# A change to a kernel

A Trainium2 kernel in raw Bass. Each change is traced through the code before it is run; then its result is given, and at the end why.

## The inputs

From the reference program:

~~~python
kernel_name = 'mk_gnn_ffn_d4_gnn_r8_38f386'
~~~

The reference program's inputs, by name, type and shape:

~~~text
x: float32 [6250, 256]
src: int32 [100000]
dst: int32 [100000]
edge_weight: float32 [100000]
L0_ffn_gate_w: float32 [256, 8]
L0_ffn_gate_b: float32 [8]
L0_ffn_w1: float32 [8, 256, 1024]
L0_ffn_b1: float32 [8, 1024]
L0_ffn_w2: float32 [8, 1024, 256]
L0_ffn_b2: float32 [8, 256]
L1_gnn_W: float32 [256, 256]
L1_gnn_a_left: float32 [8, 32]
L1_gnn_a_right: float32 [8, 32]
L1_ffn_weight: float32 [256, 256]
L1_ffn_bias: float32 [256]
L2_gnn_W: float32 [256, 256]
L2_gnn_b: float32 [256]
L2_gnn_bn_w: float32 [256]
L2_gnn_bn_b: float32 [256]
L2_ffn_gate_w: float32 [256, 8]
L2_ffn_gate_b: float32 [8]
L2_ffn_W1: float32 [8, 256, 512]
L2_ffn_b1: float32 [8, 512]
L2_ffn_W2: float32 [8, 512, 256]
L2_ffn_b2: float32 [8, 256]
L3_gnn_W_gcn: float32 [256, 64]
L3_gnn_b_gcn: float32 [64]
L3_gnn_g0: float32 [64]
L3_gnn_beta0: float32 [64]
L3_gnn_W1: float32 [64, 256]
L3_gnn_a_src1: float32 [4, 64]
L3_gnn_a_dst1: float32 [4, 64]
L3_gnn_b1: float32 [256]
L3_gnn_g1: float32 [256]
L3_gnn_beta1: float32 [256]
L3_gnn_W2: float32 [256, 256]
L3_gnn_a_src2: float32 [4, 64]
L3_gnn_a_dst2: float32 [4, 64]
L3_gnn_b2: float32 [256]
L3_gnn_g2: float32 [256]
L3_gnn_beta2: float32 [256]
L3_ffn_Wg: float32 [256, 8]
L3_ffn_bg: float32 [8]
L3_ffn_W1: float32 [8, 256, 512]
L3_ffn_b1: float32 [8, 512]
L3_ffn_W2: float32 [8, 512, 256]
L3_ffn_b2: float32 [8, 256]
~~~

## The kernel

This version passes the check below. Parts that the changes do not touch are left out, as marked.

~~~python
import numpy as np
import concourse.bass as bass
from concourse import mybir
from contextlib import ExitStack
F32 = mybir.dt.float32
BF16 = mybir.dt.bfloat16
I32 = mybir.dt.int32
ALU = mybir.AluOpType
ACT = mybir.ActivationFunctionType
AX = mybir.AxisListType
DVE, PE, ACTE = mybir.EngineType.DVE, mybir.EngineType.PE, mybir.EngineType.Activation
P = 128
# ... lines 13 to 15 left out
NP = NT * P
LAST = N_NODES - (NT - 1) * P
J = 14
CH = P * J
NC = -(-N_EDGES // CH)
EP = NC * CH
LC = N_EDGES - (NC - 1) * CH
LP, LR = divmod(LC, J)
# ... lines 24 to 26 left out
assert LR > 0 and NC <= P and NT % GROUP == 0
class Phase:
    def __init__(self, nc, name):
        self.nc, self.name, self.stack, self.sems = nc, f"{name}_{nc.next_id()}", ExitStack(), []
    def __enter__(self):
        return self
    def __exit__(self, *failed):
        self.stack.close()
        if failed[0] is None:
            self.nc.clear_and_free_semaphores(self.sems)
            self.nc.all_engine_barrier()
    def sb(self, name, shape, dt=F32):
        return self.stack.enter_context(self.nc.sbuf_tensor(f"{self.name}_{name}", shape, dt))
    def ps(self, name, shape, dt=F32):
        return self.stack.enter_context(self.nc.psum_tensor(f"{self.name}_{name}", shape, dt))
    def sem(self, name):
        self.sems.append(self.nc.alloc_semaphore(f"{self.name}_{name}"))
        return self.sems[-1]
class Chain:
    def __init__(self, eng, sem, base=0):
        self.eng, self.sem, self.base, self.n = eng, sem, base, 0
    def do(self, ins, wait=True):
        ins.then_inc(self.sem, 1)
        self.n += 1
        if wait:
            self.eng.wait_ge(self.sem, self.base + self.n)
def by_two(eng, n, body):
    with eng.Fori(0, n // 2) as i:
        body(2 * i, 0)
        body(2 * i + 1, 1)
    if n % 2:
        body(n - 1, 0)
def dram_view(ap, offset, dims):
    return bass.AP(tensor=ap.tensor, offset=offset, ap=[list(d) for d in dims])
def registers(nc, engine, values, most, waited):
    if waited:
        _, loaded = nc.values_load_multi_w_load_instructions(values, engines=(engine,), min_val=0, max_val=most)
    else:
        _, loaded = nc.values_load_multi_w_load_instructions(values, engines=(engine,), min_val=0, max_val=most,
                                                             skip_runtime_bounds_check_because="the program has made them itself, in this range")
    return loaded
class Store:
    pass
def constants(nc, g):
    with Phase(nc, "const") as ph:
        zeroed, placed, seq = ph.sem("zeroed"), ph.sem("placed"), ph.sem("seq")
        x_in, pad = ph.sem("x_in"), ph.sem("pad")
        iota_i = ph.sb("iota_i", [P, P], I32)
        with nc.Block() as block:
            @block.gpsimd
            def _(gp):
                nc.gpsimd.memset(g.slide[:, :], 0.0).then_inc(zeroed, 1)
                nc.gpsimd.memset(g.ones[:, :], 1.0).then_inc(placed, 1)
                gp.wait_ge(zeroed, 1)
                nc.gpsimd.affine_select(out=g.slide[:, :], in_=g.slide[:, :], compare_op=ALU.not_equal, fill=1.0,
                                        base=P, pattern=[[-1, 3 * P]], channel_multiplier=1).then_inc(placed, 1)
                nc.gpsimd.iota(iota_i[:, :], [[1, P]], base=0, channel_multiplier=0).then_inc(seq, 1)
            @block.vector
            def _(dv):
                nc.vector.memset(g.x[:, NT - 1, :], 0.0).then_inc(pad, 1)
                dv.wait_ge(seq, 1)
                nc.vector.tensor_copy(g.iota[:, :], iota_i[:, :]).then_inc(placed, 1)
            @block.sync
            def _(sp):
                sp.dma_start(g.x[:, 0:NT - 1, :], g.x_dram[0:(NT - 1) * P, :].rearrange("(t p) d -> p t d", p=P)).then_inc(x_in, 16)
                sp.wait_ge(pad, 1)
                sp.dma_start(g.x[0:LAST, NT - 1, :], g.x_dram[(NT - 1) * P:N_NODES, :]).then_inc(x_in, 16)
                sp.wait_ge(x_in, 32)
def edge_tables(nc, g):
    with Phase(nc, "edge") as ph:
        around = ph.sb("around", [P, NC, J + 2], I32)
        dst_i = ph.sb("dst_i", [P, NC * J], I32)
        hi_i = ph.sb("hi_i", [P, NC * J], I32)
        lo_i = ph.sb("lo_i", [P, NC * J], I32)
        hi = ph.sb("hi", [P, NC, J], BF16)
        lo = ph.sb("lo", [P, NC, J], BF16)
        iota_b = ph.sb("iota_b", [P, P], BF16)
        start = ph.sb("start", [P, NC, J])
        start_next = ph.sb("start_next", [P, NC, J])
        not_first = ph.sb("not_first", [P, NC, J])
        not_last = ph.sb("not_last", [P, NC, J])
# ... lines 108 to 135 left out
        with nc.Block() as block:
            @block.sync
            def _(sp):
# ... lines 139 to 146 left out
                sp.dma_start(g.src_idx[:, 0:full * J].rearrange("p (c j) -> p c j", j=J),
                             dram_view(src, 0, [[J, P], [CH, full], [1, J]])).then_inc(s_in, 16)
                sp.dma_start(g.src_idx[0:LP, full * J:NC * J], dram_view(src, e0, [[J, LP], [1, J]])).then_inc(s_in, 16)
                sp.dma_start(g.src_idx[LP:LP + 1, full * J:full * J + LR], dram_view(src, e0 + LP * J, [[J, 1], [1, LR]])).then_inc(s_in, 16)
# ... lines 151 to 155 left out
            def _(gp):
                nc.gpsimd.memset(g.src_idx[:, :], 0).then_inc(no_src, 1)
# ... lines 158 to 246 left out
                    nc.tensor.transpose(p_rs[:, a, :], resets[:, a, :], g.ident[:, :]).then_inc(rs_done, 1)
                pe.wait_ge(ops, 1)
                nc.tensor.matmul(p_deg[:, :], zero_b[:, 0:NT], zero_b[:, :], start=True, stop=False, skip_group_check=True)
                def count(c, s):
                    pe.wait_ge(hot, 2 * (c + 1))
                    for j in range(J):
                        last = nc.tensor.matmul(p_deg[:, :], hot_hi[:, s, j, :], hot_lo[:, s, j, :], start=False, stop=False, skip_group_check=True)
                    last.then_inc(hot_free, 1)
                by_two(pe, NC, count)
                nc.tensor.matmul(p_deg[:, :], zero_b[:, 0:NT], zero_b[:, :], start=False, stop=True, skip_group_check=True).then_inc(deg_done, 1)
                pe.wait_ge(deg_ready, 1)
                pe.wait_ge(tri_ready, 2)
                nc.tensor.matmul(p_off[:, :], tri[:, :], first[:, P - 1:P], start=True, stop=True).then_inc(off_done, 1)
                pe.wait_ge(deg_ready, 2)
                nc.tensor.transpose(p_t[:, 0, :], deg[:, :], g.ident[0:NT, 0:NT]).then_inc(t_done, 1)
                nc.tensor.transpose(p_t[:, 1, :], first[:, :], g.ident[0:NT, 0:NT]).then_inc(t_done, 1)
def setup(nc, a, out):
    g = Store()
    nc.keep = ExitStack()
    sb = lambda n, s, d=F32: nc.keep.enter_context(nc.sbuf_tensor(n, s, d))
    dr = lambda n, s, d=F32: nc.dram_tensor(n, s, d, kind="Internal").ap()
    g.a, g.out = a, out
    g.x_dram, g.src_dram, g.dst_dram = a["x"], a["src"], a["dst"]
    g.slide, g.ones, g.iota = sb("slide", [P, 3 * P]), sb("ones", [P, P]), sb("iota", [P, P])
    g.ident = g.slide[:, P:2 * P]
    g.x = sb("x", [P, NT, D])
    g.src_idx = sb("src_idx", [P, NC * J], I32)
    g.near = sb("near", [P, NC * J])
    g.fwd_reset, g.bwd_reset, g.fwd_block, g.bwd_block = (
        sb(n, [P, NC * J], BF16) for n in ("fwd_reset", "bwd_reset", "fwd_block", "bwd_block"))
    g.chunk_info, g.further_from = sb("chunk_info", [1, NC + 1, INFO], I32), sb("further_from", [1, NC], I32)
    g.deg, g.no_edges, g.first_edge = sb("deg", [P, NT]), sb("no_edges", [P, NT]), sb("first_edge", [P, NT], I32)
    g.rstd, g.shift = sb("rstd", [P, NT]), sb("shift", [P, NT])
    g.agg_wide = sb("agg", [P, NT + 1, D + 16])
    g.agg = g.agg_wide[:, 0:NT, :]
    g.table = dr("table", [NP, D + 8])
    g.inject8, g.inject4 = dr("inject8", [EP, 16]), dr("inject4", [EP, 8])
    g.resets_dram = dr("resets_dram", [NC, 2, P])
# ... lines 285 to 290 stand in the diff
        self.stats = ph.sb("n_stats", [P, NT, 6])
        self.mean, self.var, self.std, self.gap, self.eps = (ph.sb(n, [P, NT]) for n in ("n_mean", "n_var", "n_std", "n_gap", "n_eps"))
        self.measured, self.ops, self.rooted = ph.sem("n_measured"), ph.sem("n_ops"), ph.sem("n_rooted")
    def tile(self, i):
        one = bass.ds(i, 1)
        flat = lambda t: t.rearrange("p a d -> p (a d)")
        self.nc.vector.bn_stats(flat(self.stats[:, one, :]), flat(self.g.x[:, one, :])).then_inc(self.measured, 1)
    def vector(self, dv):
        V, g = self.nc.vector, self.g
        stats, mean, var, std, gap = (t[:, :] if len(t.shape) == 2 else t for t in (self.stats, self.mean, self.var, self.std, self.gap))
        ch = Chain(dv, self.ops)
        ch.do(V.memset(self.eps[:, :], LN_EPS))
        dv.wait_ge(self.measured, NT)
        ch.do(V.tensor_tensor(mean, stats[:, :, 1], stats[:, :, 4], ALU.add))
        ch.do(V.tensor_tensor(gap, stats[:, :, 1], stats[:, :, 4], ALU.subtract))
        ch.do(V.tensor_scalar(mean, mean, 0.5, None, ALU.mult))
        ch.do(V.tensor_tensor(var, stats[:, :, 2], stats[:, :, 5], ALU.add))
        ch.do(V.scalar_tensor_tensor(out=gap, in0=gap, scalar=0.25, in1=gap, op0=ALU.mult, op1=ALU.mult))
        ch.do(V.scalar_tensor_tensor(out=var, in0=var, scalar=1.0 / D, in1=gap, op0=ALU.mult, op1=ALU.add))
        dv.wait_ge(self.rooted, 1)
        ch.do(V.reciprocal(g.rstd[:, :], std))
        ch.do(V.scalar_tensor_tensor(out=g.shift[:, :], in0=mean, scalar=-1.0, in1=g.rstd[:, :], op0=ALU.mult, op1=ALU.mult))
    def scalar(self, ac):
        ac.wait_ge(self.ops, 7)
        self.nc.scalar.activation(self.std[:, :], self.var[:, :], ACT.Sqrt, bias=self.eps[:, 0:1]).then_inc(self.rooted, 1)
def layernorm_stats(nc, g):
    with Phase(nc, "ln") as ph:
        norms = Norms(nc, g, ph)
        with nc.Block() as block:
            @block.vector
            def _(dv):
                with dv.Fori(0, NT // GROUP) as i:
                    for u in range(GROUP):
                        norms.tile(GROUP * i + u)
                norms.vector(dv)
            @block.scalar
            def _(ac):
                norms.scalar(ac)
# ... lines 329 to 383 left out
def gat_table(nc, g, name, w, a_left, a_right, heads, din, out_in, table, inject, from_x):
    H, C, KB = heads, D // heads, -(-din // P)
    kp = min(din, P)
    cols = D + 3 * H
    with Phase(nc, name) as ph:
# ... lines 389 to 406 left out
        NG = NT // GROUP
# ... lines 408 to 414 left out
        rows = P if out_in else kp
        with nc.Block() as block:
            @block.sync
            def _(sp):
                sp.dma_start(w_in[0:rows, 0:OB, :], w.rearrange("(b p) n -> p b n", p=rows)).then_inc(loaded, 16)
# ... lines 420 to 422 left out
                def store(n, s):
                    sp.wait_ge(prod.taken, GROUP * n + GROUP + 2)
                    sp.dma_start(table[bass.ds(n * GROUP * P, GROUP * P), :].rearrange("(t p) d -> p t d", p=P), row[:, s, :, 0:D + H]).then_inc(stored[s], 16)
# ... lines 426 to 429 left out
            def _(gp):
                nc.gpsimd.iota(who[:, :, :], [[P, 2], [-C, H]], base=0, channel_multiplier=1).then_inc(seq, 1)
                def scatter(n, s):
# ... lines 433 to 436 left out
                    for u in range(GROUP):
                        gp.wait_ge(prod.taken, GROUP * n + u + 3)
                        gp.nop(nofuse=True)
                        gp.indirect_dma_start(inject, bass.IndirectOffsetOnAxis(idx[:, s, u:u + 1], 0), row[:, s, u, D + H:D + 3 * H], None,
# ... lines 441 to 484 left out
                prod.scalar(ac)
            @block.tensor
            def _(pe):
                pe.wait_ge(loaded, 5 * 16)
                for a in range(OB):
                    for b in range(2):
                        nc.tensor.transpose(p_w[:, 2 * a + b, 0:rows], w_in[0:rows, a, b * P:(b + 1) * P], g.ident[0:rows, 0:rows]).then_inc(wt, 1)
                pe.wait_ge(weights, 2)
                w_oi = w_in if out_in else w_tr
                for ib in range(KB):
                    for ob in range(2):
                        last = nc.tensor.matmul(p_a[0:kp, ib, :], w_oi[:, ob, ib * kp:(ib + 1) * kp], blockdiag[:, ob, :], start=(ob == 0), stop=(ob == 1))
                    last.then_inc(wa, 1)
                pe.wait_ge(weights, 3)
                prod.tensor(pe, rhs)
ATT = ("sides", "left", "forward", "carry_old", "carry", "blocked", "old", "merged", "backward", "carry_back", "blocked_back", "maximum",
       "z_left", "z_self", "z_maximum", "z_old", "fifth", "leaky", "leaky_max", "less", "less_old", "clamped")
HALF = J // 2
SPLIT = 3
def gather_pass(nc, g, name, table, width, heads=0, inject=None, begun=False):
    H = heads
    C = D // H if H else 0
    W = width + 2 * H
    HJ, Q = H * J, 2 * H
    n_att = len(ATT)
    step = {n: k + 1 for k, n in enumerate(ATT)}
    with Phase(nc, name) as ph:
        rows = ph.sb("rows", [P, R, J, W])
        hot = ph.sb("hot", [P, J, P])
        more_hot, more_near = ph.sb("more_hot", [P, 2, P]), ph.sb("more_near", [P, J])
        win = ph.sb("win", [P, W])
        moved = ph.sb("moved", [P, 2, 2 * P])
        base = ph.sb("base", [P, NT + 1])
        base_i = ph.sb("base_i", [P, NT + 1], I32)
        bank = lambda n: ph.ps(n, [P, 512])
        p_win = bank("p_win")
        p_out = [bank(f"p_out{k}") for k in range(2)]
        seq, setup_v, squared, halves, used, copied, placed, shifted, added = (
            ph.sem(n) for n in ("seq", "setup_v", "squared", "halves", "used", "copied", "placed", "shifted", "added"))
        more_near_ready, more_parts, more_used, more_copied, more_shifted, more_added = (
            ph.sem(n) for n in ("more_near_ready", "more_parts", "more_used", "more_copied", "more_shifted", "more_added"))
        got = [ph.sem(f"got{s}") for s in range(R)]
        if H:
            inj = ph.sb("inj", [P, R, J, Q])
            reset = ph.sb("reset", [Q, R, 2, P])
            a, b, m = ph.sb("a", [P, Q, J]), ph.sb("b", [P, H, J]), ph.sb("m", [P, H, J])
            fifth, z_top = ph.sb("fifth", [P, 3 * HJ + H]), ph.sb("z_top", [P, HJ + H])
            e = fifth[:, 0:2 * HJ + H]
            old = ph.sb("old", [1, H])
            carry = ph.sb("carry", [Q, R, P + 1])
            back = ph.sb("back", [H, P + 1])
            resets_f, resets_b = ph.sb("resets_f", [P, Q, J]), ph.sb("resets_b", [P, H, J])
            fold, minus = ph.sb("fold", [1, H]), ph.sb("minus", [1, H])
            p_turn, p_f, p_w, p_v, p_z = (bank(n) for n in ("p_turn", "p_f", "p_w", "p_v", "p_z"))
            p_1, p_3, p_2, p_4 = p_turn[0:Q, 0:P], p_turn[0:H, P:2 * P], p_turn[:, 2 * P:2 * P + Q], p_turn[:, 2 * P + Q:2 * P + Q + H]
            flat_v, flat_a = p_v[:, 0:Q * J], p_v[:, Q * J:2 * Q * J]
            v, most = (t.rearrange("p (q j) -> p q j", q=Q) for t in (flat_v, flat_a))
            z = p_z[:, 0:3 * HJ + H]
            weight = p_w[:, 0:HJ].rearrange("p (j h) -> p j h", h=H)
            att, weighed, turned, exped, factor, scaled, spread = (
                ph.sem(n) for n in ("att", "weighed", "turned", "exped", "factor", "scaled", "spread"))
            side = [ph.sem(f"side{s}") for s in range(R)]
        def turns(eng, body):
            for c in range(R):
                body(c, c)
            with eng.Fori(1, NC // R - 1) as i:
                for s in range(R):
                    body(R * i + s, s)
            for c in range(NC - R, NC):
                body(c, c % R)
        assert NC % R == 0 and J % 2 == 0
        first_of = lambda c: isinstance(c, int) and c == 0
        last_of = lambda c: isinstance(c, int) and c == NC - 1
        def info(engine, c, k, n):
            return registers(nc, engine, g.chunk_info[0:1, bass.ds(c, 1), k:k + n].rearrange("p a k -> p (a k)"), NT - 1 if engine == DVE else P, waited=False)
        def earlier(engine, c):
            return registers(nc, engine, g.further_from[0:1, bass.ds(c, 1)], NT - 1, waited=True)[0]
        with nc.Block() as block:
            @block.sync
            def _(sp):
                def load(c, s):
                    sp.dma_start(inj[:, s, :, :], inject[bass.ds(c * CH, CH), :].rearrange("(p j) q -> p j q", j=J)).then_inc(side[s], 16)
                    sp.dma_start(reset[:, s, :, :].rearrange("q a p -> q (a p)"),
                                 g.resets_dram[bass.ds(c, 1), :, :].rearrange("c a p -> c (a p)").to_broadcast([Q, 2 * P])).then_inc(side[s], 16)
                if H:
                    for s in range(R):
                        load(s, s)
                    with sp.Fori(0, NC // R - 1) as i:
                        for s in range(R):
                            sp.wait_ge(used, 2 * (R * i + s) + 4)
                            load(R * i + R + s, s)
# ... lines 576 to 580 stand in the diff
                    if c >= R:
# ... lines 582 to 590 stand in the diff
                once = Chain(dv, setup_v)
                dv.wait_ge(seq, 1)
                once.do(V.tensor_copy(base[:, :], base_i[:, :]))
                once.do(V.memset(g.agg_wide[:, NT if begun else 0:, 0:W], 0.0))
                V.sem_inc(added, 2)
                V.sem_inc(more_added, 1)
                if H:
                    V.sem_inc(scaled, 2)
                    once.do(V.memset(p_z[:, :], 0.0))
                    once.do(V.memset(carry[:, R - 1, P:P + 1], -BIG))
                    once.do(V.memset(back[:, P:P + 1], -BIG))
                    once.do(V.memset(minus[:, :], -1.0))
                grid = lambda t, n: t.rearrange("p (q j) -> p q j", q=n)
                def attention(c, s):
                    n = Chain(dv, att, c * n_att)
                    def do(what, ins):
                        assert ATT[n.n] == what
                        n.do(ins)
                    edges = bass.ds(c * J, J)
                    over = lambda t, q: t[:, edges].unsqueeze(1).to_broadcast([P, q, J])
                    own = inj[:, s, :, H:Q].rearrange("p j h -> p h j")
                    left = rows[:, s, :, width:width + H].rearrange("p j h -> p h j")
                    def start():
                        dv.wait_ge(side[s], c_uses(c, s, 32))
                        do("sides", V.tensor_copy(v, inj[:, s, :, :].rearrange("p j q -> p q j")))
                        dv.wait_ge(got[s], c_uses(c, s, 16 * J))
                        do("left", V.tensor_tensor(v[:, H:Q, :], left, v[:, H:Q, :], ALU.max))
                        dv.wait_ge(spread, 2 * c + 2)
                        do("forward", V.tensor_tensor_scan(a[:, :, :].rearrange("p q j -> p (q j)"), resets_f[:, :, :].rearrange("p q j -> p (q j)"), flat_v, -BIG, ALU.add, ALU.max))
                        do("carry_old", V.tensor_copy(carry[:, s, 0:1], carry[:, (s - 1) % R, P:P + 1]))
                    def carried():
                        dv.wait_ge(turned, 4 * c + 1)
                        do("carry", V.tensor_tensor_scan(carry[:, s, 1:P + 1], reset[:, s, 0, :], p_1, carry[:, s, 0:1], ALU.add, ALU.max))
                    def backward():
                        dv.wait_ge(turned, 4 * c + 2)
                        do("blocked", V.tensor_tensor(v, over(g.fwd_block, Q), p_2.unsqueeze(2).to_broadcast([P, Q, J]), ALU.add))
                        do("old", V.tensor_copy(old[0:1, :], p_2[0:1, H:Q]))
                        do("merged", V.tensor_tensor(most, a[:, :, :], v, ALU.max))
                        do("backward", V.tensor_tensor_scan(b[:, :, :].rearrange("p q j -> p (q j)")[:, ::-1], resets_b[:, :, :].rearrange("p q j -> p (q j)")[:, ::-1],
                                                            flat_a[:, HJ:2 * HJ][:, ::-1], -BIG, ALU.add, ALU.max))
                    def carried_back():
                        dv.wait_ge(turned, 4 * c + 3)
                        do("carry_back", V.tensor_tensor_scan(back[:, 0:P][:, ::-1], reset[0:H, s, 1, ::-1], p_3[:, ::-1], -BIG, ALU.add, ALU.max))
                    def exponents():
                        dv.wait_ge(turned, 4 * c + 4)
                        do("blocked_back", V.tensor_tensor(v[:, 0:H, :], over(g.bwd_block, H), p_4.unsqueeze(2).to_broadcast([P, H, J]), ALU.add))
                        do("maximum", V.tensor_tensor(m[:, :, :], b[:, :, :], v[:, 0:H, :], ALU.max))
                        do("z_left", V.tensor_tensor(grid(z[:, 0:HJ], H), most[:, 0:H, :], left, ALU.add))
                        do("z_self", V.tensor_tensor(grid(z[:, HJ:2 * HJ], H), most[:, 0:H, :], own, ALU.add))
                        do("z_maximum", V.tensor_tensor(z[:, 2 * HJ:3 * HJ], flat_a[:, 0:HJ], m[:, :, :].rearrange("p q j -> p (q j)"), ALU.add))
                        do("z_old", V.tensor_tensor(z[0:1, 3 * HJ:], most[0:1, 0:H, 0], old[0:1, :], ALU.add))
                        if not first_of(c):
                            dv.wait_ge(exped, 3 * c)
                        do("fifth", V.tensor_scalar(fifth[:, :], z, 0.2, None, ALU.mult))
                        do("leaky", V.tensor_tensor(z[:, 0:2 * HJ], z[:, 0:2 * HJ], fifth[:, 0:2 * HJ], ALU.max))
                        do("leaky_max", V.tensor_tensor(z_top[:, :], z[:, 2 * HJ:], fifth[:, 2 * HJ:], ALU.max))
                        do("less", V.tensor_tensor(grid(e[:, 0:2 * HJ], 2), grid(z[:, 0:2 * HJ], 2), z_top[:, 0:HJ].unsqueeze(1).to_broadcast([P, 2, HJ]), ALU.subtract))
                        do("less_old", V.tensor_tensor(e[0:1, 2 * HJ:], z_top[0:1, HJ:], grid(z_top[0:1, 0:HJ], H)[:, :, 0], ALU.subtract))
                        do("clamped", V.tensor_scalar(e[0:1, 2 * HJ:], e[0:1, 2 * HJ:], 0.0, None, ALU.min))
                    return start, carried, backward, carried_back, exponents
                def weighted(c, s, half):
                    dv.wait_ge(exped, 3 * c + 3)
                    js = slice(half * HALF, (half + 1) * HALF)
                    x = rows[:, s, js, 0:width].rearrange("p j (h c) -> p j h c", h=H)
                    V.tensor_tensor(x, x, weight[:, js, :].unsqueeze(3).to_broadcast([P, HALF, H, C]), ALU.mult).then_inc(weighed, 1)
                def add(c, tile):
# ... lines 657 to 668 left out
                def further(c, tile, more):
                    dv.nop(nofuse=True)
                    with dv.If(0 < more):
                        before = earlier(DVE, c)
                        with dv.Fori(0, more) as r:
                            k = nc.s_assert_within(tile + 1 + r, 1, NT - 1, skip_runtime_bounds_check_because="the loop ends at the chunk's last tile")
# ... lines 675 to 689 left out
                def turn(c, s):
                    nxt = (s + 1) % R
# ... lines 692 to 722 left out
            def _(ac):
# ... lines 724 to 731 left out
                def place(c, s):
# ... lines 733 to 735 left out
                    at, = info(ACTE, c, 3, 1)
                    nc.scalar.activation(moved[:, s % 2, :], g.slide[:, bass.ds(at, 2 * P)], ACT.Identity).then_inc(placed, 1)
# ... lines 738 to 742 left out
                def exps(c, s):
# ... lines 744 to 749 left out
                    nc.scalar.activation(rows[:, s, :, width:W].rearrange("p j (b h) -> p b h j", b=2), by_edge, ACT.Exp).then_inc(exped, 1)
# ... lines 751 to 755 left out
                def turn(c, s):
                    hots(c, 1)
                    if not last_of(c):
# ... lines 759 to 762 left out
                        if H:
                            exps(c + 1, (s + 1) % R)
# ... lines 765 to 774 left out
            def _(pe):
# ... lines 776 to 791 left out
                def further(c, s, more):
                    pe.nop(nofuse=True)
                    with pe.If(0 < more):
                        if H:
                            pe.wait_ge(weighed, 2 * c + 2)
                        if not first_of(c):
                            pe.wait_ge(copied, c)
                            pe.wait_ge(added, 2 * c + 2)
                        before = earlier(PE, c)
                        with pe.Fori(0, more) as r:
                            q = before + r
                            pe.wait_ge(more_added, 2 * q + 1)
                            for part in range(HALF):
                                pe.wait_ge(more_parts, HALF * q + part + 1)
                                for u in range(2):
                                    j = 2 * part + u
                                    last = nc.tensor.matmul(p_win[:, 0:W], more_hot[:, u, :], rows[:, s, j, :], start=(j == 0), stop=(j == J - 1))
                                last.then_inc(more_used, 1)
                            pe.wait_ge(more_copied, q + 1)
                            shift(s).then_inc(more_shifted, 1)
                            pe.wait_ge(more_added, 2 * q + 3)
                def sums(c, s, j0, j1):
                    for j in range(j0, j1):
                        if j % HALF == 0:
                            pe.wait_ge(halves, 2 * c + j // HALF + 1)
                            if H:
                                pe.wait_ge(weighed, 2 * c + j // HALF + 1)
                        last = nc.tensor.matmul(p_win[:, 0:W], hot[:, j, :], rows[:, s, j, :], start=(j == 0), stop=(j == J - 1))
                        if j % HALF == HALF - 1:
                            last.then_inc(used, 1)
                def turn(c, s):
                    nxt = (s + 1) % R
                    pe.nop(nofuse=True)
                    more, = info(PE, c, 2, 1)
                    pe.wait_ge(placed, c + 1)
                    t = (lambda k: turn_of(c + 1, nxt, k)) if H and not last_of(c) else (lambda k: None)
                    if H:
                        pe.wait_ge(exped, 3 * c + 1)
                        pe.wait_ge(scaled, 2 * c + 2)
                        nc.tensor.matmul(p_f[:, 0:H], g.ones[0:1, :], g.ones[0:1, 0:H], start=True, stop=False)
                        nc.tensor.matmul(p_f[:, 0:H], moved[0:1, s % 2, 0:P], minus[0:1, :], start=False, stop=False)
                        nc.tensor.matmul(p_f[:, 0:H], moved[0:1, s % 2, 0:P], fold[0:1, :], start=False, stop=True).then_inc(factor, 1)
                    else:
                        pe.wait_ge(got[s], c_uses(c, s, 16 * J))
                    t(0)
                    if not first_of(c):
                        shift_before(c, s)
                    t(1)
                    further(c, s, more)
                    pe.nop(nofuse=True)
                    if not first_of(c):
                        pe.wait_ge(copied, c)
                    sums(c, s, 0, SPLIT)
                    t(2)
                    sums(c, s, SPLIT, HALF)
                    t(3)
                    sums(c, s, HALF, J)
                if H:
                    for k in range(4):
                        turn_of(0, 0, k)
                turns(pe, turn)
                shift_before(NC, NC)
def c_uses(c, s, n):
    return n * (c // R + 1) if isinstance(c, int) else n * ((c - s) // R + 1)
def gat_finish(nc, g, name, table, heads, eps):
    H, C = heads, D // heads
    with Phase(nc, name) as ph:
        own = ph.sb("own", [P, 2, GROUP, D])
        total, inv = ph.sb("total", [P, NT, H]), ph.sb("inv", [P, NT, H])
        seq = ph.sem("seq")
        prod, mixed, scaled = ph.sem("prod"), ph.sem("mixed"), ph.sem("scaled")
        loaded = [ph.sem(f"loaded{s}") for s in range(2)]
        with nc.Block() as block:
            @block.sync
            def _(sp):
                for n in range(NT // GROUP):
                    if n >= 2:
                        sp.wait_ge(mixed, n - 1)
                    sp.dma_start(own[:, n % 2, :, :], table[n * GROUP * P:(n + 1) * GROUP * P, 0:D].rearrange("(t p) d -> p t d", p=P)).then_inc(loaded[n % 2], 16)
            @block.vector
            def _(dv):
                ch = Chain(dv, seq)
                weights, selfs = g.agg[:, :, D:D + H], g.agg[:, :, D + H:D + 2 * H]
                ch.do(nc.vector.tensor_tensor(selfs, selfs, g.no_edges[:, :].unsqueeze(2).to_broadcast([P, NT, H]), ALU.add))
# ... lines 876 to 954 left out
def ln_rows(nc, g, name, table):
    with Phase(nc, name) as ph:
        made, stored = ph.sem("made"), ph.sem("stored")
        with nc.Block() as block:
# ... lines 959 to 963 left out
            def _(sp):
                for n in range(NT // GROUP):
                    sp.wait_ge(made, GROUP * (n + 1))
                    sp.dma_start(table[n * GROUP * P:(n + 1) * GROUP * P, :].rearrange("(t p) d -> p t d", p=P), g.agg[:, n * GROUP:(n + 1) * GROUP, 0:D]).then_inc(stored, 16)
# ... lines 968 to 970 left out
QW = QT * P
class TableWeights:
    def __init__(self, nc, g, ph, w, a_left, a_right, heads, KB, kp):
        self.nc, self.g, self.w, self.sides, self.H, self.KB, self.kp = nc, g, w, (a_left, a_right), heads, KB, kp
        H = heads
# ... lines 976 to 1010 left out
        V, H, kp = self.nc.vector, self.H, self.kp
# ... lines 1012 to 1026 left out
        V, H, kp = self.nc.vector, self.H, self.kp
# ... lines 1028 to 1030 left out
def turned_norm(nc, g, name, kind, bias, gamma, beta, elu=False, heads=0, own_table=None, w=None, table_of=None, table=None, inject=None):
    BN_EPS, NB = 1e-5, 3
# ... lines 1033 to 1035 left out
    H = heads
    C = D // H if H else 0
    into_x = table is None
    tiles = lambda q: range(q * QT, min(NT, (q + 1) * QT))
    span = lambda q: slice(q * QT, min(NT, (q + 1) * QT))
    width = lambda q: P * len(tiles(q))
    cols_of = lambda q: slice(q * QW, q * QW + width(q))
    valid = lambda q: slice(q * QW, min(N_NODES, q * QW + width(q)))
    real = lambda q: min(N_NODES - q * QW, width(q))
    tail = real(NQ - 1)
    assert tail % 2 == 0 and 0 < tail <= QW
    with Phase(nc, name) as ph:
# ... lines 1048 to 1065 left out
        if lin:
            w_in, wt, at = ph.sb("w_in", [P, 2, D]), ph.sb("wt", [P, 2, D]), ph.sb("at", [P, 2, 2, QW])
# ... lines 1068 to 1090 left out
        with nc.Block() as block:
            @block.sync
            def _(sp):
# ... lines 1094 to 1096 left out
                def own_rows(q):
# ... lines 1098 to 1100 left out
                    sp.dma_start(own[:, q % NB, 0:len(tiles(q)), :], own_table[at_row:at_row + width(q), 0:D].rearrange("(t p) d -> p t d", p=P)).then_inc(loaded[q % NB], 16)
# ... lines 1102 to 1114 left out
                if not into_x:
                    for q in range(NQ):
                        sp.wait_ge(taken, tiles(q)[-1] + 1)
                        sp.dma_start(table[q * QW:q * QW + width(q), :].rearrange("(t p) d -> p t d", p=P), row[:, q % NB, 0:len(tiles(q)), 0:D + H]).then_inc(stored[q % NB], 16)
# ... lines 1119 to 1121 left out
            def _(gp):
# ... lines 1123 to 1137 left out
                if not into_x:
                    for q in range(NQ):
                        for t in tiles(q):
                            gp.wait_ge(taken, t + 1)
                            gp.indirect_dma_start(inject, bass.IndirectOffsetOnAxis(g.first_edge[:, t:t + 1], 0), row[:, q % NB, t - q * QT, D + H:D + 3 * H], None,
# ... lines 1143 to 1146 left out
            def _(pe):
# ... lines 1148 to 1158 left out
                def multiply(q):
# ... lines 1160 to 1162 left out
                    for ob in range(2):
                        for k in range(2):
                            last = mm(p_o[q % 2][ob][:, 0:width(q)], wt[:, k, ob * P:(ob + 1) * P], at[:, q % 2, k, 0:width(q)], start=(k == 0), stop=(k == 1))
# ... lines 1166 to 1206 left out
            def _(ac):
# ... lines 1208 to 1210 left out
                for q in range(NQ):
# ... lines 1212 to 1214 left out
                    for b in range(FB):
                        if lin:
                            last = A.activation(at[:, q % 2, b, 0:width(q)], p_t[q % 2][b][:, 0:width(q)], ACT.Identity)
                        else:
                            last = A.activation(ht[0:kp, b, cols_of(q)], p_t[q % 2][b][0:kp, 0:width(q)], ACT.Relu if gcn else ACT.Identity, bias=vec[0:kp, 0, b:b + 1])
# ... lines 1220 to 1237 left out
            def _(dv):
# ... lines 1239 to 1255 left out
                for q in range(NQ):
# ... lines 1257 to 1266 left out
                    if lin:
                        dv.wait_ge(multiplied, q + 1)
                        for b in range(2):
                            last = V.tensor_scalar(ht[:, b, cols_of(q)], p_o[q % 2][b][:, 0:width(q)], vec[:, 0, b:b + 1], None, ALU.add)
# ... lines 1271 to 1390 left out
def l3_gnn(nc, g, p):
    gcn_table(nc, g, "gcn", p["W_gcn"])
    gather_pass(nc, g, "gcnp", g.table64, 64)
    turned_norm(nc, g, "n0", "gcn", p["b_gcn"], p["g0"], p["beta0"], heads=4, w=p["W1"], table_of=(p["a_src1"], p["a_dst1"]), table=g.table4, inject=g.inject4)
    gather_pass(nc, g, "g2", g.table4, D, 4, g.inject4)
    turned_norm(nc, g, "n1", "gat", p["b1"], p["g1"], p["beta1"], elu=True, heads=4, own_table=g.table4,
                w=p["W2"], table_of=(p["a_src2"], p["a_dst2"]), table=g.table4, inject=g.inject4)
# ... lines 1398 to 1402 left out
TILES = (2 * N_NODES + E * (P - 1)) // P
# ... lines 1404 to 1430 left out
def front(nc, g, name, w, bias, top2, softmax, prefetch, room_known=None):
    K, NG = 1 + top2, NT // GROUP
    NB = 5 if top2 else NG
    with Phase(nc, name) as ph:
# ... lines 1435 to 1457 left out
        at, ind, te, tr, rem = (spare[:, end - (k + 1) * TILES:end - k * TILES] for k in range(5))
# ... lines 1459 to 1474 left out
        with nc.Block() as block:
# ... lines 1476 to 1481 left out
            def _(gp):
# ... lines 1483 to 1493 left out
                for n in range(NG):
# ... lines 1495 to 1498 left out
                    for k in range(K):
                        gp.wait_ge(put_ready, K * n + k + 1)
                        for u in range(GROUP):
                            t = n * GROUP + u
                            gp.indirect_dma_start(g.expert_rows, bass.IndirectOffsetOnAxis(put[:, k, t:t + 1], 0), row[:, n % NB, u, 0:put_w], None,
# ... lines 1504 to 1507 left out
            def _(ac):
                def normalise(t):
                    n, u = divmod(t, GROUP)
# ... lines 1511 to 1528 left out
                for t in range(NT):
# ... lines 1530 to 1532 left out
                    n, u = divmod(t, GROUP)
# ... lines 1534 to 1544 left out
            def _(pe):
                mm = nc.tensor.matmul
                def turn(t):
                    n, u = divmod(t, GROUP)
# ... lines 1549 to 1554 left out
                def multiply(t):
                    n, u = divmod(t, GROUP)
# ... lines 1557 to 1572 left out
                for t in range(NT):
# ... lines 1574 to 1576 left out
                    n, u = divmod(t, GROUP)
# ... lines 1578 to 1582 left out
            def _(dv):
# ... lines 1584 to 1652 left out
                ch.do(V.tensor_copy(at, at_i[:, :]))
                if top2:
# ... lines 1655 to 1663 left out
                    ch.do(V.tensor_scalar(tr, at, float(P), None, ALU.mult))
                    ch.do(V.tensor_scalar(rem, at, -float(P), count[:, 0:1], ALU.mult, ALU.add))
                    for e in range(1, E):
                        ch.do(V.tensor_scalar(ind, at, bases[:, e - 1:e], None, ALU.is_ge))
# ... lines 1668 to 1680 left out
                else:
                    RT = ROOM // P
                    ch.do(V.tensor_scalar(count[:, :], count[:, :], float(CAP), None, ALU.min))
                    ch.do(V.tensor_scalar(te[:, 0:RT], at[:, 0:RT], float(P), who[:, 0:1], ALU.mult, ALU.add))
# ... lines 1685 to 1699 left out
def clear_rest(eng, g, zero, sem, e):
    def write(r, rows, q, parts):
        part = rows // P * RW // parts
        assert part <= ZERO and part * parts == rows // P * RW
        region = g.expert_rows[bass.ds(r * REGION + ROOM, rows), :].rearrange("(p r) w -> p (r w)", p=P)
# ... lines 1705 to 1712 left out
class RoomWeights:
    def __init__(self, nc, own, w1, b1, w2, b2):
# ... lines 1715 to 1720 left out
        self.w_in = [nc.alloc_semaphore(f"e0_w_in{s}") for s in range(2)]
# ... lines 1722 to 1732 left out
class TileWeights:
    def __init__(self, nc, g, own, w1, b1, w2, b2):
# ... lines 1735 to 1744 left out
        self.w_in = nc.alloc_semaphore(f"{name}_w_in")
# ... lines 1746 to 1754 left out
def experts_by_room(nc, g, name, wt):
# ... lines 1756 to 1760 left out
    with Phase(nc, name) as ph:
# ... lines 1762 to 1790 left out
        with nc.Block() as block:
            @block.sync
            def _(sp):
                def rows(e):
                    sp.dma_start(xin[:, :, :], g.expert_rows[bass.ds(e * REGION, ROOM), :].rearrange("(t p) d -> p t d", p=P)).then_inc(x_in, 16)
                rows(0)
                def expert(e, s):
                    if not final(e):
# ... lines 1799 to 1802 left out
                        rows(e + 1)
# ... lines 1804 to 1848 left out
            def _(gp):
# ... lines 1850 to 1864 left out
                def expert(e, s):
# ... lines 1866 to 1871 left out
                    for t in range(RT):
                        gp.wait_ge(made, RT * e + t + 1)
                        gp.nop(nofuse=True)
                        gp.indirect_dma_start(g.back, bass.IndirectOffsetOnAxis(idx[:, s, t:t + 1], 0), y[:, t % NY, :], None,
# ... lines 1876 to 1954 left out
def experts_by_tile(nc, g, name, wt):
    F, HB = wt.F, wt.HB
    w1s, b1s, w2s, w_in = wt.w1s, wt.b1s, wt.w2s, wt.w_in
    with Phase(nc, name) as ph:
# ... lines 1959 to 1980 left out
        with nc.Block() as block:
            @block.sync
            def _(sp):
# ... lines 1984 to 1987 left out
                def load(i, s, at):
# ... lines 1989 to 1993 left out
                    sp.dma_start(xin[:, s, :], g.expert_rows[bass.ds(starts[at], P), :]).then_inc(x_in[s], 16)
# ... lines 1995 to 1997 left out
            def _(gp):
                def scatter(i, s, at):
# ... lines 2000 to 2002 left out
                    gp.indirect_dma_start(g.back, bass.IndirectOffsetOnAxis(idx[:, s:s + 1], 0), y[:, s, :], None,
# ... lines 2004 to 2008 left out
            def _(pe):
# ... lines 2010 to 2012 left out
                def turn(i, s, at):
# ... lines 2014 to 2018 left out
                def first(i, s, at):
                    pe.wait_ge(copied, i + 3)
                    pe.wait_ge(biased, i + 1)
                    for k in range(2):
                        last = nc.tensor.matmul(p_h[s % 2][:, :], xt[:, s % 2, k, :], w1s[:, of(at), k * F:(k + 1) * F].rearrange("p a f -> p (a f)"), start=(k == 0), stop=(k == 1))
                    last.then_inc(up, 1)
                def turn_hidden(i, s, at):
# ... lines 2026 to 2030 left out
                def second(i, s, at):
                    pe.wait_ge(h_copied, i + 3)
                    pe.wait_ge(made, i + 1)
                    for b in range(HB):
                        last = nc.tensor.matmul(p_y[s % 2][:, :], ht[:, s % 2, b, :], w2s[:, of(at), b * D:(b + 1) * D].rearrange("p a f -> p (a f)"), start=(b == 0), stop=(b == HB - 1))
# ... lines 2036 to 2039 left out
            def _(ac):
                nc.scalar.sem_inc(copied, 2)
                nc.scalar.sem_inc(curved, 2)
                def copy(i, s, at):
# ... lines 2044 to 2046 left out
                def curve(i, s, at):
# ... lines 2048 to 2052 left out
            def _(dv):
# ... lines 2054 to 2058 left out
                def bias(i, s, at):
                    dv.wait_ge(up, i + 3)
                    dv.wait_ge(curved, i + 1)
                    nc.vector.tensor_tensor(hb[:, s % 2, :], p_h[s % 2][:, :], b1s[:, of(at), :].rearrange("p a f -> p (a f)"), ALU.add).then_inc(biased, 1)
                def out(i, s, at):
# ... lines 2064 to 2066 left out
                    nc.vector.tensor_tensor(y[:, s, :], p_y[s % 2][:, :], b2s[:, of(at), :].rearrange("p a f -> p (a f)"), ALU.add).then_inc(made, 1)
                def copy_hidden(i, s, at):
# ... lines 2069 to 2071 left out
                def number(i, s, at):
# ... lines 2073 to 2082 left out
def combine(nc, g, name, weights, measured=False, out=None):
    K, NG, NB = len(weights), NT // GROUP, 3
    with Phase(nc, name) as ph:
# ... lines 2086 to 2088 left out
        got = [ph.sem(f"got{s}") for s in range(NB)]
        plain = weights[0] is None
        per = K * (1 if plain else GROUP)
        with nc.Block() as block:
            @block.sync
            def _(sp):
                for n in range(NG):
                    if n >= NB:
                        sp.wait_ge(used, per * (n - NB + 1))
                    for k in range(K):
                        at = k * NP + n * GROUP * P
                        sp.dma_start(row[:, n % NB, k, :, :], g.back[at:at + GROUP * P, :].rearrange("(t p) d -> p t d", p=P)).then_inc(got[n % NB], 16)
            @block.scalar
            def _(ac):
                if measured:
                    norms.scalar(ac)
                if out is not None:
                    for n in range(NG):
                        ac.wait_ge(used, per * (n + 1))
                        at, full = n * GROUP * P, GROUP if n < NG - 1 else GROUP - 1
                        ac.dma_start(out[at:at + full * P, :].rearrange("(t p) d -> p t d", p=P), g.x[:, n * GROUP:n * GROUP + full, :]).then_inc(stored, 16)
# ... lines 2110 to 2112 left out
            def _(dv):
                V = nc.vector
                done = 0
                for n in range(NG):
                    dv.wait_ge(got[n % NB], 16 * K * (n // NB + 1))
# ... lines 2118 to 2170 left out
LU = 56
# ... lines 2172 to 2180 left out
def rotations(nc, g):
    with Phase(nc, "rot") as ph:
# ... lines 2183 to 2191 left out
        back_i, back = g.src_idx, ph.sb("back", [P, TP])
        keys, key8, edge = ph.sb("keys", [P, NUNIT * LU]), ph.sb("key8", [P, 8]), ph.sb("edge", [P, NUNIT * LU], I32)
        ids, got = ph.sb("ids", [P, LU], I32), ph.sb("got", [P, LU, 4])
# ... lines 2195 to 2202 left out
        (e_w, e_turns, e_src, e_dst, e_sin, e_half, e_cos, e_in, e_early, e_event, e_plain, e_reset, e_incl, e_is, e_d1, e_pc, e_psn,
         e_alpha, e_beta, e_c, e_s, e_tmp, e_read, e_self) = (small("e_" + n) for n in (
             "w", "turns", "src", "dst", "sin", "half", "cos", "in", "early", "event", "plain", "reset", "incl", "is", "d1", "pc", "psn",
             "alpha", "beta", "c", "s", "tmp", "read", "self"))
# ... lines 2207 to 2212 left out
        before, after = ph.sb("before", [P, P]), ph.sb("after", [P, P])
# ... lines 2214 to 2246 left out
        PER_E, PER_S = 56, 28
# ... lines 2248 to 2251 left out
        with nc.Block() as block:
# ... lines 2253 to 2279 left out
            def _(gp):
# ... lines 2281 to 2296 left out
                with gp.Fori(0, n) as q:
                    gp.wait_ge(to_ready, q + 1)
                    gp.nop(nofuse=True)
                    for k in range(TB):
                        gp.indirect_dma_start(g.steps, bass.IndirectOffsetOnAxis(e_to[:, k:k + 1], 0), e_rec[:, k, :], None,
# ... lines 2302 to 2308 left out
                with gp.Fori(0, n) as i:
# ... lines 2310 to 2314 left out
                    for k in range(LU):
                        gp.indirect_dma_start(got[:, k, :], None, g.late_records, bass.IndirectOffsetOnAxis(ids[:, k:k + 1], 0)).then_inc(fetched, 16)
# ... lines 2317 to 2319 left out
            def _(dv):
# ... lines 2321 to 2523 left out
                with dv.Fori(0, units) as i:
                    dv.wait_ge(fetched, 16 * LU * (i + 1))
                    s = Chain(dv, ao, 4 * LU * i)
                    for k in range(LU):
                        one, other = f[k % 2], oh[k % 2]
                        s.do(V.tensor_scalar(one[:, :], iota[:, :], got[:, k, 2:3], got[:, k, 0:1], ALU.is_equal, ALU.mult), wait=False)
                        s.do(V.tensor_scalar(other[:, :], iota[:, :], got[:, k, 2:3], got[:, k, 1:2], ALU.is_equal, ALU.mult))
# ... lines 2531 to 2587 left out
            def _(pe):
# ... lines 2589 to 2607 left out
                with pe.Fori(0, n) as b:
                    at = PER_S * b
                    pe.wait_ge(so, at + COEFS)
# ... lines 2611 to 2615 left out
                    for k in range(LEVELS):
# ... lines 2617 to 2621 left out
                        pe.wait_ge(so, at + (T_MADE if k == 0 else LEVEL + k))
                        mm(p_t[:, 0:D], now[:, 1, :], t[:, :], start=True, stop=True).then_inc(applied, 1)
                    pe.wait_ge(so, at + LEVEL + LEVELS)
# ... lines 2625 to 2663 left out
def gnn_ffn_stack(nc, a, out):
# ... lines 2665 to 2671 left out
    gat_table(nc, g, "t1", a["L1_gnn_W"], a["L1_gnn_a_left"], a["L1_gnn_a_right"], 8, D, True, g.table, g.inject8, True)
    gather_pass(nc, g, "g1", g.table, D, 8, g.inject8)
    gat_finish(nc, g, "f1", g.table, 8, 1e-16)
# ... lines 2675 to 2698 left out
~~~

## The check

Each version is built for the chip and then run in the instruction-level simulator with its race detector on. The run must end, and the outputs must be finite and agree with the reference within bounds. A version can fail by a data race, a semaphore race, a deadlock, NaN or inf, wrong values, a read of memory that it has not written, or a refusal by the build. The simulator fills memory that was never written with NaN and refuses most reads of bytes that still belong to an earlier tile.

## Change 1, to the kernel above

~~~diff
--- before.py
+++ after.py
@@ -285,6 +285,7 @@
     g.filled = nc.alloc_semaphore("filled")
     return g
 R = 4
+UNDER_WAY = 3
 class Norms:
     def __init__(self, nc, g, ph):
         self.nc, self.g = nc, g
@@ -575,6 +576,9 @@
                             load(R * i + R + s, s)
             @block.gpsimd
             def _(gp):
+                def landed(read):
+                    chunk, j = divmod(read, J)
+                    return 16 * (J * (chunk // R) + j + 1)
                 nc.gpsimd.iota(base_i[:, :], [[P, NT + 1]], base=0, channel_multiplier=0).then_inc(seq, 1)
                 for c in range(NC):
                     s = c % R
@@ -582,9 +586,9 @@
                         gp.wait_ge(used, 2 * (c - R) + 4)
                     for j in range(J):
                         at = c * J + j
+                        if at >= UNDER_WAY:
+                            gp.wait_ge(got[(at - UNDER_WAY) // J % R], landed(at - UNDER_WAY))
                         gp.indirect_dma_start(rows[:, s, j, 0:width + H], None, table, bass.IndirectOffsetOnAxis(g.src_idx[:, at:at + 1], 0)).then_inc(got[s], 16)
-                    if H:
-                        gp.wait_ge(got[s], 16 * J * (c // R + 1))
             @block.vector
             def _(dv):
                 V = nc.vector
~~~

### Trace

1. The diff, hunk by hunk.
- Hunk 1 adds the constant `UNDER_WAY = 3`.
- Hunk 2 adds `landed(read)` in the GpSimd block of `gather_pass`. It computes a target value for the semaphores `got[s]`.
- Hunk 3 adds, before each gather `at >= 3`, a wait on `got[(at - 3) // J % R]` for `landed(at - 3)`. It removes the chunk-end wait `gp.wait_ge(got[s], 16 * J * (c // R + 1))`, which stood under `if H`. Touched: `got[0..3]`, `rows[:, s, j, :]`. No buffer, shape or bank changes.

2. Who increments `got[s]`: each `indirect_dma_start(rows[:, s, j, ...]).then_inc(got[s], 16)`. With J = 14, one chunk puts 224 on one semaphore. The printed waits of the passing code are on whole chunks: `c_uses(c, s, 16 * J)` on VectorE in `start()`, the same on TensorE when H = 0, and the removed GpSimd line.

3. The new targets by hand, J = 14, R = 4.
- at = 0, 1, 2: no wait. Three gathers are issued onto `got[0]`.
- at = 3: read 0, chunk 0, j 0, wait `got[0] >= 16`.
- at = 4: read 1, `got[0] >= 32`, gathers 0..3 issued, 64 at most.
- at = 14 (c = 1, j = 0): read 11, `got[0] >= 192`; all 14 gathers of chunk 0 are issued, 224 at most.
- at = 16: read 13, `got[0] >= 224`.
- at = 17: read 14, chunk 1, `got[1] >= 16`, gathers 14..16 issued.
- Middle, at = 59 (c = 4, j = 3): read 56, chunk 4, slot 0, 16·(14·1 + 1) = 240; issued on `got[0]`: 14 + 3 gathers, 272.
- Last, at = 14·NC − 1: read has j = 10 of chunk NC − 1, target 16·(14·(NC/4 − 1) + 11), with 13 gathers of that chunk issued.

4. Can a new wait hang? Each target counts gathers up to at − 3, all issued earlier in the same stream, and a gather needs only `g.src_idx` and `table`. The `used` wait `2 * (c - R) + 4` depends on chunk c − R being summed, whose gathers are issued chunks earlier. Every target is reachable, so no cycle forms.

5. Which increments meet the wait at at = 3? Gathers 0, 1 and 2 are in flight on `got[0]` with nothing between them, and the wait asks for 16 of 48. The Trainium skill, DMA: Bandwidth & Descriptors, states that a GpSimd DMA posts its 16 as separate +1 writes from 16 engines. It warns that with two DMAs in flight on one semaphore, the later one's early completions can fill the count meant for the earlier one, and that nothing orders DMAs across the engines. So 16 can be gather 0 whole, gather 2 whole, or a mix of all three. The same holds for every target with j < 13: up to two younger gathers on the same semaphore are under way. Only the j = 13 targets, such as 224 at at = 16, equal everything issued on that semaphore. This is a wait that different increments can meet.

6. Where is it first reached? The first printed call is `gather_pass(nc, g, "g1", g.table, D, 8, g.inject8)`, and the new wait is not under `if H`, so every call has it. It occurs at the fourth gather of the first pass, whatever the data, after only the `iota` on that engine.

7. Do the readers of `rows` lose their ordering? VectorE waits `got[s] >= 224·(c // R + 1)`. Gathers of chunk c + 4 on that semaphore are issued only after `gp.wait_ge(used, 2 * (c - R) + 4)`; for chunk 4 that is `used >= 4`, the sums of chunk 0, which follow the reader's wait of 224 through `weighed` (H) or TensorE's own wait (H = 0). The count of 224 therefore means all fourteen gathers landed, and the reads stay ordered.

8. What went with the removed wait? It held chunk c + 1's gathers until chunk c had landed. The j = 13 waits now do that three gathers later, and the slots differ. At the end, GpSimd no longer waits for the last three gathers itself; VectorE's whole-chunk wait for chunk NC − 1 covers them before the phase closes. Lines after the gather loop, if any, are not printed. Overwrites of `rows[:, s]` remain behind the `used` wait.

9. Build: the added instructions are plain `wait_ge` with Python integers, no larger than the whole-chunk values already waited for. No new operand or memory appears.

10. Weighing: no deadlock, no unordered access to `rows`, values unchanged, since the partial waits only throttle issue and guard no data. The fault is the partial-count wait of step 5, present on every schedule, first at `got[0] >= 16` with three gathers in flight. The residual doubt is whether the detector treats same-queue gathers as completing in order. The forecast is a semaphore race in the first `gather_pass`.

Verdict before the run: it fails with a semaphore race (chance of passing: 22 in 100).

### Result

The version failed with a semaphore race.

~~~text
SemaphoreRace: Pool (I-7655) waits for semaphore $115 g1_7538_got0 >= 16, which can be met by Pool (I-7646) (incremented it to 16) and also by Pool (I-7652) (incremented it to 48): on hardware the wait may pass after either.
~~~

## Trying a fix

Step 5 already found this: Pool's wait for g1_7538_got0 >= 16 has three gathers on that semaphore in flight. The message's increments to 16 and 48 are the first and third of them. A repair can give each gather under way its own semaphore, while the readers keep their whole-chunk counts on got.

~~~diff
--- before.py
+++ after.py
@@ -526,4 +526,5 @@
             ph.sem(n) for n in ("more_near_ready", "more_parts", "more_used", "more_copied", "more_shifted", "more_added"))
         got = [ph.sem(f"got{s}") for s in range(R)]
+        flow = [ph.sem(f"flow{k}") for k in range(UNDER_WAY)]
         if H:
             inj = ph.sb("inj", [P, R, J, Q])
@@ -578,6 +579,6 @@
             def _(gp):
                 def landed(read):
-                    chunk, j = divmod(read, J)
-                    return 16 * (J * (chunk // R) + j + 1)
+                    gp.wait_ge(flow[read % UNDER_WAY], 16 * (read // UNDER_WAY + 1))
+                    nc.gpsimd.sem_inc(got[read // J % R], 16)
                 nc.gpsimd.iota(base_i[:, :], [[P, NT + 1]], base=0, channel_multiplier=0).then_inc(seq, 1)
                 for c in range(NC):
@@ -588,6 +589,8 @@
                         at = c * J + j
                         if at >= UNDER_WAY:
-                            gp.wait_ge(got[(at - UNDER_WAY) // J % R], landed(at - UNDER_WAY))
-                        gp.indirect_dma_start(rows[:, s, j, 0:width + H], None, table, bass.IndirectOffsetOnAxis(g.src_idx[:, at:at + 1], 0)).then_inc(got[s], 16)
+                            landed(at - UNDER_WAY)
+                        gp.indirect_dma_start(rows[:, s, j, 0:width + H], None, table, bass.IndirectOffsetOnAxis(g.src_idx[:, at:at + 1], 0)).then_inc(flow[at % UNDER_WAY], 16)
+                for read in range(NC * J - UNDER_WAY, NC * J):
+                    landed(read)
             @block.vector
             def _(dv):
~~~

Each flow semaphore has one gather outstanding, so every Pool wait counts all that was issued on it. Pool then raises got by 16 in order, and readers still see 224 per chunk. A chunk's last three are announced inside the next chunk, after a used wait that needs sums only three chunks back, so no cycle appears. The risks are three more semaphores, sem_inc with 16 on Pool, and left-out lines that look further ahead. Chance of passing: 85 in 100.

The patched version passed the check.

The pass confirms that one `flow` semaphore per gather under way ends the race and that raising `got` from Pool serves every reader. That cures the fault and keeps three gathers under way; the version was not run on a chip. It gives up early notice: a chunk's last three gathers are announced only inside the next chunk, behind its `used` wait where it has one (from chunk R on), and those of the last chunk after the loop. The forecast's worry about left-out lines did not come true in the check.

## Why change 1 failed

The rule is in the message and in the Trainium skill, DMA: Bandwidth & Descriptors: DMAs in flight on one semaphore can fill each other's count, so a wait for only some of them does not show which have landed. The printed `got` waits of the first kernel were safe because each asked for a whole chunk, 224 per use, and the slot's next gathers were held behind the `used` wait.

On a chip (not run) the partial wait could pass early, but it only throttles issue. Readers of `rows` kept their whole-chunk waits, so the printed code shows no harm to data.

The trace in hindsight. Step 8 miscounts: the removed wait stood before gather 14 and the j = 13 wait stands at `at` = 16, so it comes two gathers later, not three; this does not touch the verdict. Step 8 is also wrong that lines after the gather loop are not printed: the diff shows `@block.vector` directly after the loop, so there are none. Step 5 decided it, and the targets of step 3 recount correctly. Step 6 placed the fault in the `g1` pass, which the semaphore's name confirms; its "first printed call" holds only within `gnn_ffn_stack`, since the `gcnp` and `g2` calls in `l3_gnn` are printed earlier in the listing. The doubt of step 10 is settled for this wait: the detector does not treat the increments of same-queue gathers on one semaphore as landing in order. Step 7 follows `used` and `weighed` partly through VectorE lines that are left out. The failing run stopped at the race without testing it; the patched version kept the `used` wait and the readers' whole-chunk waits, and passed. The trace named no second fault, and none showed once the race was gone.

To carry over. When a change adds a wait to limit how many DMAs are in flight, compare each target with the total of all increments issued on that semaphore so far. A smaller target can be met by a younger DMA, unless that DMA is ordered after the ones the target counts. To wait for one DMA while younger ones are in flight, give each its own semaphore; a wait for the whole total can share one.
